# A change to a kernel

A Trainium2 kernel in raw Bass. Each change is traced through the code before it is run; then its result is given, and at the end why.

## The inputs

From the reference program:

~~~python
kernel_name = 'mk_flamingo_gated_d1_seqx_r4_a3a7af'
~~~

The reference program's inputs, by name, type and shape:

~~~text
x: float32 [16, 256, 256]
ctx_1024: float32 [16, 256, 256]
g_xattn: float32 [1]
g_ffn: float32 [1]
L0_xattn_wq: float32 [256, 256]
L0_xattn_wk: float32 [256, 256]
L0_xattn_wv: float32 [256, 256]
L0_ffn_Wg: float32 [8, 256]
L0_ffn_W1: float32 [8, 704, 256]
L0_ffn_W2: float32 [8, 704, 256]
L0_ffn_W3: float32 [8, 256, 704]
~~~

## The kernel

This version passes the check below. Parts that the changes do not touch are left out, as marked.

~~~python
from contextlib import ExitStack
import numpy as np
import concourse.bass as bass
from concourse import mybir
ALU = mybir.AluOpType
ACT = mybir.ActivationFunctionType
F32 = mybir.dt.float32
BF16 = mybir.dt.bfloat16
F16 = mybir.dt.float16
I32 = mybir.dt.int32
U32 = mybir.dt.uint32
AX_X = mybir.AxisListType.X
P = 128
EPS = 1e-5
TOP_K = 2
ONE = 1 << 23
XN_EXP = 11
def gated_cross_attention_and_experts(nc, x, ctxT, g_xattn, g_ffn, wqT, wkT, wv, WgT, W1T, W2T, W3T, out):
    B, S, D = x.shape
    E = WgT.shape[1]
    H = W3T.shape[0]
    T = B * S
    KD = D // P
    KT = S // P
    NT = T // P
    KH, KF = 6, 4
# ... lines 27 to 29 left out
    ROW = D + 16
    W_AT, ID_AT = D, D + E
    RING = 8
    REGION = T + P
    MOE_TILES = (TOP_K * T + E * (P - 1)) // P
    BANK = 512
    ARENA = 6656
    PLAN = 5120
    assert S == KT * P and D == KD * P and KT == 2 and KD == 2 and E == 8 and HB <= BANK and B % 2 == 0
    assert sum(HC) == H and KF * P <= BANK and RING % 2 == 0
# ... lines 40 to 45 stand in the diff
    out_v = out[0:T].rearrange("(b t p) d -> b p t d", p=P, t=KT)
    W1_v = W1T.rearrange("(c p) (e h) -> p c e h", p=P, e=E)
    W2_v = W2T.rearrange("(c p) (e h) -> p c e h", p=P, e=E)
    W3_v = W3T[0:KF * P].rearrange("(k p) e d -> p k e d", p=P)
    W3_w = W3T[KF * P:H].rearrange("(k p) e d -> p k e d", p=HL)
    xs = nc.dram_tensor("rows_by_expert", (E * REGION, ROW), F32, kind="Internal").ap()
    with ExitStack() as ctx:
        def sb(name, shape, dt=F32):
            return ctx.enter_context(nc.sbuf_tensor(name, shape, dt))
        def sem(name):
            return ctx.enter_context(nc.semaphore(name))
        psum = ctx.enter_context(nc.psum_tensor("psum", [P, 8, BANK], F32))
        bank = [psum[:, i, :] for i in range(8)]
        arena = ctx.enter_context(nc.sbuf_tensor("arena", [P, ARENA], F32))
        def carve(at, shape, rows=P):
# ... lines 61 to 67 left out
        w1 = [sb(f"w1_{n}", [P, KD, E * H], F16) for n in ("hi", "lo")]
        w2 = [sb(f"w2_{n}", [P, KD, E * H], F16) for n in ("hi", "lo")]
        w3 = [sb(f"w3_{n}", [P, KH, E * D], F16) for n in ("hi", "lo")]
        wg = [sb(f"wg_{n}", [P, KD, E], F16) for n in ("hi", "lo")]
        w12_in = sb("w12_in", [P, 2, KD, H])
# ... lines 73 to 79 stand in the diff
        wk_t = carve(5632, [KD, D])
        wv_s = sb("wv_s", [P, KD, D])
        wg_s = sb("wg_s", [P, KD, E])
        qk = sb("qk", [P, KD, D])
        ident = sb("ident", [P, P])
        ident16 = sb("ident16", [P, P], F16)
        ones_f = sb("ones_f", [P, P])
        before = sb("before", [P, P], BF16)
        ones = sb("ones", [P, P], BF16)
        neg_half = sb("neg_half", [P, 4])
        iota_e = sb("iota_e", [P, E])
        region_of = sb("region_of", [P, E])
        token = sb("token", [P, NT], I32)
# ... lines 93 to 96 left out
        tanh_g = sb("tanh_g", [P, 2])
        xa = sb("xa", [P, RING * KT, D])
        xn2r = sb("xn2r", [P, 2, KT, ROW])
        xn2f = carve(0, [KT, D])
        ctx_s = carve(1024, [2, KD, S])
        stats = sb("stats", [P, 2, 4, 6])
# ... lines 103 to 108 stand in the diff
        v_s = carve(4096, [2, KT, D])
# ... lines 110 to 123 stand in the diff
        place = sb("place", [P, KT, E])
        placed = sb("placed", [P, KT, TOP_K, E])
        slot_i = sb("slot_i", [P, 2, KT * TOP_K], I32)
        cnt = sb("cnt", [P, E])
        cnt_i = sb("cnt_i", [P, E], I32)
# ... lines 129 to 148 left out
        at = 2 * ROW + 2 * D
# ... lines 150 to 171 left out
        s_sq = sem("s_sq")
        s_ssq = sem("s_ssq")
        s_half = sem("s_half")
        s_scale = sem("s_scale")
        s_hi12 = sem("s_hi12")
        s_hi3 = sem("s_hi3")
        s_lo12 = sem("s_lo12")
        s_lo3 = sem("s_lo3")
        s_wg = sem("s_wg")
# ... lines 181 to 186 stand in the diff
        s_st1 = sem("s_st1")
        s_st2 = sem("s_st2")
        s_mv = sem("s_mv")
        s_ve = sem("s_ve")
        s_rstd = sem("s_rstd")
        s_xn1 = sem("s_xn1")
        s_xn2 = sem("s_xn2")
        s_t1 = sem("s_t1")
        s_t1_copied = sem("s_t1_copied")
        s_z = sem("s_z")
        s_z_copied = sem("s_z_copied")
        s_v = sem("s_v")
        s_v_copied = sem("s_v_copied")
        s_sc = sem("s_sc")
        s_max = sem("s_max")
# ... lines 202 to 208 stand in the diff
        s_t2 = sem("s_t2")
        s_t2_copied = sem("s_t2_copied")
        s_rt = sem("s_rt")
# ... lines 212 to 218 stand in the diff
        s_seen = sem("s_seen")
        s_rank = sem("s_rank")
        s_place = sem("s_place")
        s_placed = sem("s_placed")
        s_slot = sem("s_slot")
        s_scat = [sem(f"s_scat{k}") for k in range(2)]
# ... lines 225 to 250 left out
        t1_ps = bank[0].rearrange("p (c s) -> p c s", c=KD)
        z_ps = bank[1].rearrange("p (c s) -> p c s", c=KD)
        v_ps = bank[2].rearrange("p (t d) -> p t d", t=KT)
        sc_ps = bank[3].rearrange("p (t s) -> p t s", t=KT)
        pt_ps = bank[4].rearrange("p (t s) -> p t s", t=KT)
        o_ps = bank[5].rearrange("p (t d) -> p t d", t=KT)
        t2_ps = bank[6].bitcast(F16).rearrange("p (h c s) -> p h c s", h=2, c=KD)
        rt_ps = bank[7][:, 0:KT * E]
        rank_ps = bank[7][:, 64:64 + KT * E]
        cnt_ps = bank[7][:, 128:128 + E]
        ssq_ps = bank[7][:, 192:194]
# ... lines 262 to 266 left out
        def at_least(eng, s, v):
            if not (isinstance(v, int) and v <= 0):
                eng.wait_ge(s, v)
        def wait_alone(eng, s, v):
            if not (isinstance(v, int) and v <= 0):
                if not isinstance(v, int):
                    v = eng.to_reg(v)
                eng.wait_ge(s_const, CONSTS)
                eng.wait_ge(s, v)
        def x_at(i, k):
            return KT * (2 * (i % (RING // 2)) + k)
        def over_batches(eng, step):
            def peeled(n):
                step(n, n // 2, n % 2, lambda m: 0 <= m < B)
            for n in range(-2, 4):
                peeled(n)
# ... lines 283 to 299 stand in the diff
        @block.sync
        def _(sp):
            def load_x(m, i, k):
                at_least(sp, s_st1, m - 1)
                at_least(sp, s_x2st[k], 16 * (i - RING // 2 + 1))
                row = x_v[bass.ds(m, 1)].rearrange("a p t d -> (a p) t d")
                sp.dma_start(xa[:, bass.ds(x_at(i, k), KT), :], row).then_inc(s_x[k], 16)
            def load_ctx(m, k):
                at_least(sp, s_v, m - 1)
                row = ctx_v[bass.ds(m, 1)].rearrange("a p c s -> (a p) c s")
                sp.dma_start(ctx_s[:, k], row).then_inc(s_ctx[k], 16)
            def load_w12(m, e, k):
                at_least(sp, s_lo12, m - 1)
                src = (W1_v, W2_v)[k][:, :, bass.ds(e, 1), :].rearrange("p c e h -> p c (e h)")
                sp.dma_start(w12_in[:, k], src).then_inc(s_w12[k], 16)
            def load_w3(e):
                at_least(sp, s_lo3, e)
                sp.dma_start(w3_in[:, 0:KF, :], W3_v[:, :, bass.ds(e, 1), :].rearrange("p k e d -> p k (e d)")).then_inc(s_w3, 16)
                sp.dma_start(w3_in[0:HL, KF:KH, :], W3_w[:, :, bass.ds(e, 1), :].rearrange("p k e d -> p k (e d)")).then_inc(s_w3, 16)
            load_x(0, 0, 0)
            sp.dma_start(wq_t, wqT.rearrange("(c p) d -> p c d", p=P)).then_inc(s_w, 16)
            sp.dma_start(wk_t, wkT.rearrange("(c p) d -> p c d", p=P)).then_inc(s_w, 16)
            load_ctx(0, 0)
            sp.dma_start(wv_s[:], wv.rearrange("(c p) d -> p c d", p=P)).then_inc(s_w, 16)
            load_x(1, 0, 1)
            sp.dma_start(wg_s[:], WgT.rearrange("(c p) e -> p c e", p=P)).then_inc(s_w, 16)
            with nc.allow_non_contiguous_dma(reason="one gate to every partition"):
                sp.dma_start(gates[:, 0:1], g_xattn.rearrange("(a n) -> a n", a=1).to_broadcast([P, 1])).then_inc(s_gate, 16)
                sp.dma_start(gates[:, 1:2], g_ffn.rearrange("(a n) -> a n", a=1).to_broadcast([P, 1])).then_inc(s_gate, 16)
# ... lines 329 to 349 stand in the diff
                sp.dma_start(xs[bass.ds(at, P), :], zrow[:]).then_inc(s_pad, 16)
            for k in range(2):
                sp.wait_ge(s_scat[k], 16 * KT * TOP_K * (B // 2))
            sp.wait_ge(s_pad, 16 * E)
            sp.wait_ge(s_map, 1)
            def load_rows(i, k):
                at_least(sp, s_xgt, i - 1)
                at_least(sp, s_meta, i - 1)
                at = sp.value_load(row_i[0:1, bass.ds(i, 1)], min_val=0, max_val=E * REGION - P)
                sp.dma_start(xg[:, k, :], xs[bass.ds(at, P), :]).then_inc(s_xg[k], 16)
# ... lines 360 to 368 left out
            for k in range(2):
                sp.wait_ge(s_add[k], 16 * ((MOE_TILES + 1 - k) // 2))
        @block.gpsimd
        def _(pool):
            pool.memset(ident[:], 0.0).then_inc(s_pool, 1)
            pool.memset(ones[:], 1.0).then_inc(s_pool, 1)
# ... lines 375 to 390 left out
            pool.tensor_copy(ident16[:], ident[:])
            pool.iota(token[:], [[P, NT]], base=0, channel_multiplier=1)
            pool.iota(iota_e[:], [[1, E]], base=0, channel_multiplier=0, allow_small_or_imprecise_dtypes=True)
            pool.iota(region_of[:], [[REGION, E]], base=0, channel_multiplier=0, allow_small_or_imprecise_dtypes=True)
# ... lines 395 to 423 stand in the diff
            pool.wait_ge(s_dummy, 16)
            def add_rows(i, j, k):
                if k == 0:
                    if not (isinstance(i, int) and i == 0):
# ... lines 428 to 431 left out
                pool.indirect_dma_start(
                    out=out[:, :], out_offset=bass.IndirectOffsetOnAxis(ap=id_s[:, k:k + 1], axis=0),
                    in_=y_s[:, k, :], in_offset=None, compute_op=ALU.add).then_inc(s_add[k], 16)
# ... lines 435 to 442 left out
        def _(act):
            act.wait_ge(s_gate, 32)
            act.activation(tanh_g[:], gates[:], ACT.Tanh).then_inc(s_tanh, 1)
            act.wait_ge(s_qk, 1)
            act.activation(qk[:], z_ps, ACT.Copy).then_inc(s_qk_copied, 1)
            act.wait_ge(s_w, 64)
            act.activation(wg[0][:].bitcast(BF16), wg_s[:], ACT.Square,
# ... lines 450 to 461 stand in the diff
                                         accum_out=ssq[:, 0:1])
                    if k == 1:
                        wait_alone(act, s_w3, 32 * i + 32)
# ... lines 465 to 496 stand in the diff
                if on(i):
                    act.wait_ge(s_g, i + 1)
                    at_least(act, s_hmul, i)
                    act.activation(act_g, g_ps, ACT.Silu, scale=g_unscale[:, bass.ds(i, 1)]).then_inc(s_silu, 1)
                if on(i - 1):
                    act.wait_ge(s_ht, i)
                    act.activation(hid_t[0][:, 0:KF, :], ht_ps[0], ACT.Copy).then_inc(s_ht_a, 1)
                    act.activation(hid_t[0][0:HL, KF:KH, :], ht_ps[1], ACT.Copy).then_inc(s_ht_a, 1)
# ... lines 505 to 508 left out
                    act.activation(y_s[:, 1 - k, :], y_ps, ACT.Copy, scale=y_scale[:, 1 - k:2 - k]).then_inc(s_y_copied, 1)
            over_moe_tiles(act, moe_step)
        @block.tensor
        def _(pe):
# ... lines 513 to 520 left out
            pe.wait_ge(s_sq, 1)
            pe.matmul(ssq_ps[:, 0:1], ones_f[:], ssq[:, 0:1], start=True, stop=True).then_inc(s_ssq, 1)
# ... lines 523 to 527 left out
            def product(dst, left, right):
                for t in range(2):
                    for c in range(2):
                        ins = pe.matmul(dst[:, t, :], left[:, c, t * P:(t + 1) * P], right[:, c, :],
                                        start=(c == 0), stop=(c == 1))
                return ins
            def step(n, i, k, on):
                if on(n):
                    pe.wait_ge(s_ctx[k], 16 * i + 16)
                    at_least(pe, s_z_copied, n)
# ... lines 538 to 564 stand in the diff
                            for c in range(KD):
# ... lines 566 to 581 stand in the diff
                    turn(t1_ps, xn1[:, 1 - k], KT, KD).then_inc(s_t1, 1)
            over_batches(pe, step)
            pe.wait_ge(s_seen, B)
            pe.wait_ge(s_place, B)
            pe.matmul(cnt_ps, ones[:], seen[:, 0, 0, :], start=True, stop=True).then_inc(s_cnt, 1)
            pe.wait_ge(s_lo12, 2 * E)
            pe.wait_ge(s_lo3, E)
# ... lines 589 to 604 left out
            def moe_step(i, j, k, on):
                if on(i):
# ... lines 607 to 609 left out
                    to_hidden(g_ps, w1, e, k).then_inc(s_g, 1)
                if on(i - 1):
                    pe.wait_ge(s_h, i)
                    at_least(pe, s_ht_b, 2 * i - 2)
                    for c in range(KH):
                        dst = ht_ps[0][:, c, :] if c < KF else ht_ps[1][:, c - KF, :]
# ... lines 616 to 620 left out
                if on(i):
                    at_least(pe, s_hmul, i)
                    to_hidden(u_ps, w2, e, k).then_inc(s_u, 1)
                if on(i - 1):
# ... lines 625 to 627 left out
                    for q, (h_part, w_part) in enumerate(PARTS):
                        for c in range(KH):
                            ins = pe.matmul(y_ps, hid_t[h_part][0:HC[c], c, :], w3[w_part][0:HC[c], c, bass.ds(e1 * D, D)],
                                            start=(q == 0 and c == 0), stop=(q == 2 and c == KH - 1))
                    ins.then_inc(s_y, 1)
            over_moe_tiles(pe, moe_step)
        @block.vector
# ... lines 635 to 734 stand in the diff
                    dve.wait_ge(s_place, m + 1)
                    for c in range(TOP_K):
                        ins = dve.tensor_tensor(placed[:, :, c, :], hot[:, :, c, :], place[:], ALU.mult)
# ... lines 738 to 775 stand in the diff
                plan[0] += 1
                ins.then_inc(s_plan, 1)
                dve.wait_ge(s_plan, plan[0])
            dve.wait_ge(s_cnt, 1)
# ... lines 780 to 795 left out
            link(dve.tensor_tensor(tile_row, tile_row, tile_off, ALU.add))
            link(dve.tensor_scalar(is_over, iota_i[:], tile_end[:, E - 1:E], None, ALU.is_ge))
            link(dve.tensor_scalar(tile_off[0:1], tile_row[0:1], -float(P), pad_f[0:1, E - 1:E], ALU.mult, ALU.add))
            link(dve.tensor_tensor(tile_off[0:1], tile_off[0:1], is_over[0:1], ALU.mult))
# ... lines 800 to 805 stand in the diff
                                   iota_e[:].unsqueeze(1).to_broadcast([P, MOE_TILES, E]), ALU.is_equal))
            link(dve.tensor_tensor(past_n, is_past, w_unscale[:, 0, :].bitcast(F32).unsqueeze(1).to_broadcast([P, MOE_TILES, E]), ALU.mult))
            dve.tensor_reduce(g_unscale[:], past_n, AX_X, ALU.add).then_inc(s_map, 1)
            link(dve.tensor_tensor(y_unscale[:], is_past, unscale_y[:].unsqueeze(1).to_broadcast([P, MOE_TILES, E]), ALU.mult))
            def take_rows(i, k):
                dve.wait_ge(s_xgt, i + 1)
                dve.tensor_copy(xg_t[:, k], xgt_ps).then_inc(s_xgt_copied, 1)
                dve.tensor_tensor(wsel[:, k], xg[:, k, W_AT:W_AT + E],
                                  y_unscale[:, bass.ds(i, 1), :].rearrange("p a e -> p (a e)"), ALU.mult).then_inc(s_wsel, 1)
                dve.wait_ge(s_wsel, i + 1)
                dve.tensor_reduce(wsum[:, k:k + 1], wsel[:, k], AX_X, ALU.add)
            def moe_step(i, j, k, on):
                if on(i - 1):
                    for h in range(2):
                        dve.wait_ge(s_ht_a, 2 * i - 1 + h)
                        rows, cols = (P, slice(0, KF)) if h == 0 else (HL, slice(KF, KH))
                        dve.tensor_tensor(hid_t[1][0:rows, cols, :], ht_ps[h], hid_t[0][0:rows, cols, :], ALU.subtract).then_inc(s_ht_b, 1)
                if on(i + 1):
                    take_rows(i + 1, 1 - k)
                if on(i):
# ... lines 826 to 828 left out
                    dve.tensor_tensor(hid, u_ps, act_g, ALU.mult).then_inc(s_hmul, 1)
# ... lines 830 to 835 left out
                    dve.tensor_scalar(h_exp[:], h_cap[:].bitcast(I32), 255 * ONE, None, ALU.bitwise_and).then_inc(s_hexp, 1)
                    dve.wait_ge(s_hexp, i + 1)
                    dve.tensor_scalar(h_scale[:], h_exp[:], -1.0, 268.0 * ONE, ALU.mult, ALU.add)
                    dve.tensor_scalar(h_unscale[:], h_exp[:], -14.0 * ONE, None, ALU.add).then_inc(s_hscale, 1)
                    dve.wait_ge(s_hscale, i + 1)
                    dve.tensor_scalar(hid, hid, h_scale[:].bitcast(F32), None, ALU.mult).then_inc(s_h, 1)
# ... lines 842 to 875 left out
~~~

## The check

Each version is built for the chip and then run in the instruction-level simulator with its race detector on. The run must end, and the outputs must be finite and agree with the reference within bounds. A version can fail by a data race, a semaphore race, a deadlock, NaN or inf, wrong values, a read of memory that it has not written, or a refusal by the build. The simulator fills memory that was never written with NaN and refuses most reads of bytes that still belong to an earlier tile.

## Change 1, to the kernel above

~~~diff
--- before.py
+++ after.py
@@ -40,6 +40,7 @@
     assert E * 2 == B
     PARTS = [(0, 0), (1, 0), (0, 1)]
     CONSTS = 2
+    UNROLL = 4
     ch = [sum(HC[:c]) for c in range(KH)]
     x_v = x.rearrange("b (t p) d -> b p t d", p=P)
     ctx_v = ctxT.rearrange("b (c p) s -> b p c s", p=P)
@@ -73,7 +74,8 @@
         w3_in = sb("w3_in", [P, KH, D])
         ssq = sb("ssq", [P, 2])
         rt_unscale = sb("rt_unscale", [P, 1], I32)
-        half_exp = sb("half_exp", [P, 2], I32)
+        rt_half = sb("rt_half", [P, 1], I32)
+        halves = sb("halves", [P, 3, E], I32)
         w_scale = sb("w_scale", [P, 2], I32)
         w_unscale = sb("w_unscale", [P, 3, E], I32)
         wq_t = carve(5120, [KD, D])
@@ -103,6 +105,8 @@
         mv = sb("mv", [P, 2, 4, 2])
         var_eps = sb("var_eps", [P, 2, 4])
         rstd = sb("rstd", [P, 2, 4])
+        neg_mean = sb("neg_mean", [P, 2, 4])
+        shift = sb("shift", [P, 2, 4])
         xn1 = carve(2048, [2, KT, D])
         xn1_t = carve(3072, [KD, S])
         z_s = carve(3584, [KD, S])
@@ -110,14 +114,11 @@
         nmax = sb("nmax", [P, 2, KT])
         probs = carve(5120, [KT, S])
         sums = sb("sums", [P, 2, KT])
-        rsum = sb("rsum", [P, KT])
         oscale = sb("oscale", [P, KT])
         probs_t = carve(5632, [KT, S])
         xn2_t = carve(6144, [512]).bitcast(F16).rearrange("p (h c s) -> p h c s", h=2, c=KD)
-        rscore = sb("rscore", [P, KT, E])
         top8 = sb("top8", [P, KT, 8])
         idx8 = sb("idx8", [P, KT, 8], U32)
-        idx_f = sb("idx_f", [P, KT, TOP_K])
         hot = sb("hot", [P, KT, TOP_K, E])
         mask = sb("mask", [P, KT, E], BF16)
         seen = sb("seen", [P, 2, 2, E], BF16)
@@ -181,6 +182,8 @@
         s_pool = sem("s_pool")
         s_x2st = [sem(f"s_x2st{k}") for k in range(2)]
         s_xf = sem("s_xf")
+        s_xh = sem("s_xh")
+        s_pow = sem("s_pow")
         s_dummy = sem("s_dummy")
         s_x = [sem(f"s_x{k}") for k in range(2)]
         s_ctx = [sem(f"s_ctx{k}") for k in range(2)]
@@ -202,7 +205,6 @@
         s_exp = sem("s_exp")
         s_pt = sem("s_pt")
         s_pt_copied = sem("s_pt_copied")
-        s_rsum = sem("s_rsum")
         s_oscale = sem("s_oscale")
         s_pv = sem("s_pv")
         s_x2 = sem("s_x2")
@@ -212,7 +214,6 @@
         s_rcopy = sem("s_rcopy")
         s_top = sem("s_top")
         s_idx = sem("s_idx")
-        s_idxf = sem("s_idxf")
         s_hot = sem("s_hot")
         s_mask = sem("s_mask")
         s_seen1 = sem("s_seen1")
@@ -283,17 +284,19 @@
             with eng.Fori(2, B // 2 - 1) as i:
                 for k in range(2):
                     step(2 * i + k, i, k, lambda m: True)
-            for n in range(B - 2, B + 2):
+            for n in range(B - 2, B + 3):
                 peeled(n)
-        def over_moe_tiles(eng, step):
+        def over_moe_tiles(eng, step, before=lambda i, n: None):
             def peeled(i):
+                before(i, 1)
                 step(i, i // 2, i % 2, lambda m: 0 <= m < MOE_TILES)
-            first, last = 4, MOE_TILES - 2 - MOE_TILES % 2
+            first, last = 4, (MOE_TILES - 1) // UNROLL * UNROLL
             for i in range(-1, first):
                 peeled(i)
-            with eng.Fori(first // 2, last // 2) as j:
-                for k in range(2):
-                    step(2 * j + k, j, k, lambda m: True)
+            with eng.Fori(first // UNROLL, last // UNROLL) as r:
+                before(UNROLL * r, UNROLL)
+                for u in range(UNROLL):
+                    step(UNROLL * r + u, UNROLL // 2 * r + u // 2, u % 2, lambda m: True)
             for i in range(last, MOE_TILES + 1):
                 peeled(i)
         block = ctx.enter_context(nc.Block())
@@ -329,21 +332,25 @@
             load_w12(0, 0, 0)
             sp.wait_ge(s_const, CONSTS)
             sp.dma_start(out[T:T + P, :], zrow[:, 0:D]).then_inc(s_dummy, 16)
-            def step(m, i, k, x_on=True, more=True):
-                if x_on:
-                    load_x(m + 2, i + 1, k)
-                if more:
-                    load_ctx(m + 1, 1 - k)
+            load_x(2, 1, 0)
+            load_x(3, 1, 1)
+            load_ctx(1, 1)
+            def step(m, i, k, on):
+                if on(m + 4):
+                    load_x(m + 4, i + 2, k)
+                if on(m + 2):
+                    load_ctx(m + 2, k)
+                if on(m + 1):
                     load_w12(m + 1, i + k, 1 - k)
                 if k == 0:
                     load_w3(i)
             for m in range(6):
-                step(m, m // 2, m % 2)
-            with sp.Fori(3, E - 1) as i:
+                step(m, m // 2, m % 2, lambda m: True)
+            with sp.Fori(3, B // 2 - 2) as i:
                 for k in range(2):
-                    step(2 * i + k, i, k)
-            for k in range(2):
-                step(B - 2 + k, E - 1, k, False, k == 0)
+                    step(2 * i + k, i, k, lambda m: True)
+            for m in range(B - 4, B):
+                step(m, m // 2, m % 2, lambda m: m < B)
             sp.wait_ge(s_pad_at, 1)
             for e in range(E):
                 at = sp.value_load(pad_i[0:1, e:e + 1], min_val=e * REGION, max_val=e * REGION + T)
@@ -395,29 +402,34 @@
             pool.iota(iota_i[:], [[1, MOE_TILES]], base=0, channel_multiplier=0,
                       allow_small_or_imprecise_dtypes=True).then_inc(s_const, CONSTS)
             def step(n, i, k, on):
-                a, b = (0 if on(n - 1) else 2), (4 if on(n + 2) else 2)
-                if a < b:
-                    wait_alone(pool, s_mv, n + 3)
-                if on(n - 1):
-                    ins = pool.tensor_scalar(var_eps[:, k, 0:2], mv[:, k, 0:2, 1], EPS, 2.0 ** (-2 * XN_EXP), ALU.add, ALU.mult)
-                if on(n + 2):
-                    ins = pool.tensor_scalar(var_eps[:, k, 2:4], mv[:, k, 2:4, 1], EPS, None, ALU.add)
-                if a < b:
-                    ins.then_inc(s_ve, 1)
-                    pool.wait_ge(s_ve, n + 3)
-                    pool.tensor_tensor(rstd[:, k, a:b], var_eps[:, k, a:b], neg_half[:, a:b], ALU.pow).then_inc(s_rstd, 1)
-                if on(n - 1):
-                    pool.wait_ge(s_xf, n)
-                    pool.tensor_tensor(xn2r[:, 1 - k, :, D // 2:D].bitcast(F16), xn2f,
-                                       xn2r[:, 1 - k, :, 0:D // 2].bitcast(F16), ALU.subtract).then_inc(s_xn2, 1)
-                if on(n - 2):
-                    wait_alone(pool, s_slot, n - 1)
+                if on(n - 2):
+                    pool.wait_ge(s_xh, n - 1)
+                    pool.wait_ge(s_xf, n - 1)
+                    pool.tensor_tensor(xn2r[:, k, :, D // 2:D].bitcast(F16), xn2f,
+                                       xn2r[:, k, :, 0:D // 2].bitcast(F16), ALU.subtract).then_inc(s_xn2, 1)
+                if on(n - 3):
+                    wait_alone(pool, s_slot, n - 2)
                     for t in range(KT):
                         for c in range(TOP_K):
                             col = t * TOP_K + c
                             pool.indirect_dma_start(
-                                out=xs[:, :], out_offset=bass.IndirectOffsetOnAxis(ap=slot_i[:, k, col:col + 1], axis=0),
-                                in_=xn2r[:, k, t, :], in_offset=None).then_inc(s_scat[k], 16)
+                                out=xs[:, :], out_offset=bass.IndirectOffsetOnAxis(ap=slot_i[:, 1 - k, col:col + 1], axis=0),
+                                in_=xn2r[:, 1 - k, t, :], in_offset=None).then_inc(s_scat[1 - k], 16)
+                a, b = (0 if on(n - 1) else 2), (4 if on(n + 2) else 2)
+                if a < b:
+                    if on(n):
+                        pool.wait_ge(s_xn1, n + 1)
+                    wait_alone(pool, s_mv, n + 3)
+                if on(n - 1):
+                    pool.tensor_scalar(var_eps[:, k, 0:2], mv[:, k, 0:2, 1], EPS, 2.0 ** (-2 * XN_EXP), ALU.add, ALU.mult)
+                if on(n + 2):
+                    pool.tensor_scalar(var_eps[:, k, 2:4], mv[:, k, 2:4, 1], EPS, None, ALU.add)
+                if a < b:
+                    pool.tensor_scalar(neg_mean[:, k, a:b], mv[:, k, a:b, 0], -1.0, None, ALU.mult).then_inc(s_ve, 1)
+                    pool.wait_ge(s_ve, n + 3)
+                    pool.tensor_tensor(rstd[:, k, a:b], var_eps[:, k, a:b], neg_half[:, a:b], ALU.pow).then_inc(s_pow, 1)
+                    pool.wait_ge(s_pow, n + 3)
+                    pool.tensor_tensor(shift[:, k, a:b], neg_mean[:, k, a:b], rstd[:, k, a:b], ALU.mult).then_inc(s_rstd, 1)
             over_batches(pool, step)
             for k in range(2):
                 pool.wait_ge(s_x2st[k], 16 * (B // 2))
@@ -450,12 +462,57 @@
                            accum_out=ssq[:, 0:1]).then_inc(s_sq, 1)
             act.wait_ge(s_scale, 1)
             act.activation(wg[0][:], wg_s[:], ACT.Copy, scale=w_scale[:, 0:1].bitcast(F32)).then_inc(s_wg, 1)
+            def norm(dst, at, t, col):
+                return act.activation(dst, xa[:, bass.ds(at + t, 1), :].rearrange("p a d -> p (a d)"), ACT.Identity,
+                                      scale=rstd[:, col[0], col[1] + t:col[1] + t + 1], bias=shift[:, col[0], col[1] + t:col[1] + t + 1])
             def step(n, i, k, on):
+                if on(n - 2) or on(n + 1):
+                    wait_alone(act, s_rstd, n + 2)
+                if on(n - 2):
+                    if not (isinstance(n, int) and n < 3):
+                        wait_alone(act, s_xn2, n - 2)
+                    for t in range(KT):
+                        ins = norm(xn2f[:, t, :], x_at(i - 1, k), t, (1 - k, 0))
+                    ins.then_inc(s_xf, 1)
                 if on(n):
                     act.wait_ge(s_z, n + 1)
                     act.activation(z_s, z_ps, ACT.Copy).then_inc(s_z_copied, 1)
+                if on(n + 1):
+                    if not (isinstance(n, int) and n < 1):
+                        wait_alone(act, s_t1, n)
+                    for t in range(KT):
+                        ins = norm(xn1[:, 1 - k, t, :], x_at(i + k, 1 - k), t, (1 - k, 2))
+                    ins.then_inc(s_xn1, 1)
+                if on(n):
                     act.wait_ge(s_v, n + 1)
-                    act.activation(v_s[:, k], v_ps, ACT.Copy).then_inc(s_v_copied, 1)
+                    act.activation(v_s[:, k], v_ps, ACT.Copy, scale=tanh_g[:, 0:1]).then_inc(s_v_copied, 1)
+                if on(n - 1):
+                    act.wait_ge(s_pt, n)
+                    act.activation(probs_t, pt_ps, ACT.Copy).then_inc(s_pt_copied, 1)
+                    wait_alone(act, s_scale, n + 1)
+                    e = i - 1 + k
+                    act.activation((w1, w2)[1 - k][0][:, :, bass.ds(e * H, H)], w12_in[:, 1 - k], ACT.Copy,
+                                   scale=w_scale[:, 0:1].bitcast(F32)).then_inc(s_hi12, 1)
+                if on(n - 2):
+                    act.wait_ge(s_t2, n - 1)
+                    act.activation(xn2_t, t2_ps, ACT.Copy).then_inc(s_t2_copied, 1)
+                    act.wait_ge(s_x2, n - 1)
+                    at_least(act, s_x2st[k], 16 * (i - 1))
+                    act.dma_start(out_v[bass.ds(n - 2, 1)].rearrange("a p t d -> (a p) t d"),
+                                  xa[:, bass.ds(x_at(i - 1, k), KT), :]).then_inc(s_x2st[k], 16)
+                if on(n):
+                    act.wait_ge(s_max, n + 1)
+                    for t in range(KT):
+                        ins = act.activation(probs[:, t, :], sc_ps[:, t, :], ACT.Exp, bias=nmax[:, k, t:t + 1],
+                                             accum_out=sums[:, k, t:t + 1])
+                    ins.then_inc(s_exp, 1)
+                if on(n - 1) and k == 0:
+                    act.activation(w3[0][:, :, bass.ds(e * D, D)], w3_in[:], ACT.Copy,
+                                   scale=w_scale[:, 1:2].bitcast(F32)).then_inc(s_hi3, 1)
+                if on(n + 1):
+                    act.wait_ge(s_t1, n + 2)
+                    act.activation(xn1_t, t1_ps, ACT.Copy).then_inc(s_t1_copied, 1)
+                if on(n):
                     act.wait_ge(s_w12[k], 16 * i + 16)
                     wait_alone(act, s_ssq, n + 1)
                     ins = act.activation((w1, w2)[k][0][:, :, bass.ds(i * H, H)].bitcast(BF16), w12_in[:, k], ACT.Square,
@@ -465,32 +522,6 @@
                         ins = act.activation(w3[0][:, :, bass.ds(i * D, D)].bitcast(BF16), w3_in[:], ACT.Square,
                                              accum_out=ssq[:, 1:2])
                     ins.then_inc(s_sq, 1)
-                if on(n - 1):
-                    act.wait_ge(s_pt, n)
-                    act.activation(probs_t, pt_ps, ACT.Copy).then_inc(s_pt_copied, 1)
-                if on(n - 2):
-                    act.wait_ge(s_t2, n - 1)
-                    act.activation(xn2_t, t2_ps, ACT.Copy).then_inc(s_t2_copied, 1)
-                    act.wait_ge(s_x2, n - 1)
-                    at_least(act, s_x2st[k], 16 * (i - 1))
-                    act.dma_start(out_v[bass.ds(n - 2, 1)].rearrange("a p t d -> (a p) t d"),
-                                  xa[:, bass.ds(x_at(i - 1, k), KT), :]).then_inc(s_x2st[k], 16)
-                if on(n):
-                    act.wait_ge(s_max, n + 1)
-                    for t in range(KT):
-                        ins = act.activation(probs[:, t, :], sc_ps[:, t, :], ACT.Exp, bias=nmax[:, k, t:t + 1],
-                                             accum_out=sums[:, k, t:t + 1])
-                    ins.then_inc(s_exp, 1)
-                if on(n + 1):
-                    act.wait_ge(s_t1, n + 2)
-                    act.activation(xn1_t, t1_ps, ACT.Copy).then_inc(s_t1_copied, 1)
-                if on(n):
-                    wait_alone(act, s_scale, n + 2)
-                    act.activation((w1, w2)[k][0][:, :, bass.ds(i * H, H)], w12_in[:, k], ACT.Copy,
-                                   scale=w_scale[:, 0:1].bitcast(F32)).then_inc(s_hi12, 1)
-                    if k == 1:
-                        act.activation(w3[0][:, :, bass.ds(i * D, D)], w3_in[:], ACT.Copy,
-                                       scale=w_scale[:, 1:2].bitcast(F32)).then_inc(s_hi3, 1)
             over_batches(act, step)
             act.wait_ge(s_map, 2)
             def moe_step(i, j, k, on):
@@ -538,27 +569,39 @@
                     product(z_ps, qk, ctx_s[:, k]).then_inc(s_z, 1)
                     at_least(pe, s_v_copied, n)
                     product(v_ps, ctx_s[:, k], wv_s).then_inc(s_v, 1)
-                if on(n - 1):
+                if on(n - 3):
+                    pe.wait_ge(s_seen1, n - 2)
+                    pe.wait_ge(s_rcopy, n - 2)
+                    pe.matmul(rank_ps, before[:], mask[:].rearrange("p t e -> p (t e)"), start=True, stop=False)
+                    pe.matmul(rank_ps, ones[:], seen[:, 1 - k].rearrange("p t e -> p (t e)"),
+                              start=False, stop=True).then_inc(s_rank, 1)
+                if on(n - 1):
+                    pe.wait_ge(s_sq, n + 1)
+                    w = 2 - k
+                    pe.matmul(ssq_ps[:, 0:w], ones_f[:], ssq[:, 0:w], start=True, stop=True).then_inc(s_ssq, 1)
                     pe.wait_ge(s_exp, n)
                     at_least(pe, s_pt_copied, n - 1)
                     turn(pt_ps, probs, KT, KT).then_inc(s_pt, 1)
+                if on(n):
+                    pe.wait_ge(s_z_copied, n + 1)
+                    pe.wait_ge(s_t1_copied, n + 1)
+                    product(sc_ps, xn1_t, z_s).then_inc(s_sc, 1)
                 if on(n - 2):
                     pe.wait_ge(s_xn2, n - 1)
                     at_least(pe, s_t2_copied, n - 2)
                     for h in range(2):
                         ins = turn(t2_ps[:, h], xn2r[:, k, :, h * D // 2:(h + 1) * D // 2].bitcast(F16), KT, KD, ident16)
                     ins.then_inc(s_t2, 1)
-                if on(n):
-                    pe.wait_ge(s_z_copied, n + 1)
-                    pe.wait_ge(s_t1_copied, n + 1)
-                    product(sc_ps, xn1_t, z_s).then_inc(s_sc, 1)
-                    at_least(pe, s_place, n - 2)
-                    pe.wait_ge(s_sq, n + 2)
-                    w = 1 + k
-                    pe.matmul(ssq_ps[:, 0:w], ones_f[:], ssq[:, 0:w], start=True, stop=True).then_inc(s_ssq, 1)
+                if on(n - 1):
+                    pe.wait_ge(s_pt_copied, n)
+                    pe.wait_ge(s_v_copied, n)
+                    at_least(pe, s_x2, n - 1)
+                    product(o_ps, probs_t, v_s[:, 1 - k]).then_inc(s_pv, 1)
                 if on(n - 2):
                     pe.wait_ge(s_t2_copied, n - 1)
                     at_least(pe, s_place, n - 2)
+                    if on(n - 1):
+                        pe.wait_ge(s_scale, n + 1)
                     pe.wait_ge(s_wg, 2)
                     for t in range(KT):
                         for q, (a, b) in enumerate(PARTS):
@@ -566,16 +609,6 @@
                                 ins = pe.matmul(rt_ps[:, t * E:(t + 1) * E], xn2_t[:, a, c, t * P:(t + 1) * P], wg[b][:, c, :],
                                                 start=(q == 0 and c == 0), stop=(q == 2 and c == KD - 1))
                     ins.then_inc(s_rt, 1)
-                if on(n - 1):
-                    pe.wait_ge(s_pt_copied, n)
-                    pe.wait_ge(s_v_copied, n)
-                    at_least(pe, s_x2, n - 1)
-                    product(o_ps, probs_t, v_s[:, 1 - k]).then_inc(s_pv, 1)
-                if on(n - 2):
-                    pe.wait_ge(s_seen1, n - 1)
-                    pe.matmul(rank_ps, before[:], mask[:].rearrange("p t e -> p (t e)"), start=True, stop=False)
-                    pe.matmul(rank_ps, ones[:], seen[:, k].rearrange("p t e -> p (t e)"),
-                              start=False, stop=True).then_inc(s_rank, 1)
                 if on(n + 1):
                     pe.wait_ge(s_xn1, n + 2)
                     at_least(pe, s_t1_copied, n + 1)
@@ -635,100 +668,37 @@
         def _(dve):
             dve.wait_ge(s_const, CONSTS)
             dve.wait_ge(s_tanh, 1)
-            def scales(w, n):
-                dve.tensor_scalar(half_exp[:, 0:w], ssq_ps[:, 0:w].bitcast(I32), 24, None,
+            def scales(half_exp, w, n):
+                dve.tensor_scalar(half_exp, ssq_ps[:, 0:w].bitcast(I32), 24, None,
                                   ALU.logical_shift_right).then_inc(s_half, 1)
                 dve.wait_ge(s_half, n + 2)
-                dve.tensor_scalar(w_scale[:, 0:w], half_exp[:, 0:w], -float(ONE), 203.0 * ONE, ALU.mult,
+                dve.tensor_scalar(w_scale[:, 0:w], half_exp, -float(ONE), 203.0 * ONE, ALU.mult,
                                   ALU.add).then_inc(s_scale, 1)
-            def unscale(dst, col, less):
-                return dve.tensor_scalar(dst, half_exp[:, col:col + 1], float(ONE), float((51 - less) * ONE), ALU.mult, ALU.add)
+            def unscale(dst, half_exp, less):
+                return dve.tensor_scalar(dst, half_exp, float(ONE), float((51 - less) * ONE), ALU.mult, ALU.add)
             dve.wait_ge(s_ssq, 1)
-            scales(1, -1)
-            unscale(rt_unscale[:], 0, XN_EXP)
+            scales(rt_half[:], 1, -1)
+            unscale(rt_unscale[:], rt_half[:], XN_EXP)
             dve.wait_ge(s_scale, 1)
             dve.wait_ge(s_wg, 1)
             dve.scalar_tensor_tensor(out=wg[1][:], in0=wg_s[:], scalar=w_scale[:, 0:1].bitcast(F32), in1=wg[0][:],
                                      op0=ALU.mult, op1=ALU.subtract).then_inc(s_wg, 1)
+            def tile(at, t):
+                return xa[:, bass.ds(at + t, 1), :].rearrange("p a d -> p (a d)")
             def step(n, i, k, on):
-                if on(n + 2):
-                    m = n + 2
-                    at = x_at(i + 1, k)
-                    wait_alone(dve, s_x[k], 16 * (i + 1) + 16)
-                    for t in range(KT):
-                        ins = dve.bn_stats(stats[:, k, 2 + t, :], xa[:, bass.ds(at + t, 1), :].rearrange("p a d -> p (a d)"))
-                    ins.then_inc(s_st1, 1)
-                    wait_alone(dve, s_st1, m + 1)
-                    for t in range(KT):
-                        ins = dve.bn_aggr(mv[:, k, 2 + t, :], stats[:, k, 2 + t, :])
-                    if not on(n - 1):
-                        ins.then_inc(s_mv, 1)
-                if on(n - 1):
-                    dve.wait_ge(s_exp, n)
-                    dve.reciprocal(rsum[:], sums[:, 1 - k, :]).then_inc(s_rsum, 1)
-                    dve.wait_ge(s_rsum, n)
-                    dve.tensor_scalar(oscale[:], rsum[:], tanh_g[:, 0:1], None, ALU.mult).then_inc(s_oscale, 1)
-                if on(n):
-                    dve.wait_ge(s_sc, n + 1)
-                    dve.tensor_reduce(nmax[:, k, :], sc_ps, AX_X, ALU.max, negate=True).then_inc(s_max, 1)
-                    dve.wait_ge(s_ssq, n + 2)
-                    if on(n - 2):
-                        dve.wait_ge(s_rt, n - 1)
-                    at_least(dve, s_hi12, n)
-                    scales(1 + k, n)
-                    unscale(w_unscale[:, k, bass.ds(i, 1)], 0, XN_EXP)
-                    if k == 1:
-                        unscale(w_unscale[:, 2, bass.ds(i, 1)], 1, 0)
-                if on(n - 2):
-                    m = n - 2
-                    dve.wait_ge(s_rt, m + 1)
-                    dve.tensor_scalar(rscore[:].rearrange("p t e -> p (t e)"), rt_ps, rt_unscale[:].bitcast(F32), None,
-                                      ALU.mult).then_inc(s_rcopy, 1)
-                    wait_alone(dve, s_rcopy, m + 1)
-                    for t in range(KT):
-                        ins = dve.max(top8[:, t, :], rscore[:, t, :])
-                    ins.then_inc(s_top, 1)
-                    wait_alone(dve, s_top, m + 1)
-                    for t in range(KT):
-                        ins = dve.max_index(idx8[:, t, :], top8[:, t, :], rscore[:, t, :])
-                    ins.then_inc(s_idx, 1)
-                    dve.tensor_copy(xn2r[:, k, :, ID_AT].bitcast(I32), token[:, bass.ds(KT * m, KT)])
-                    dve.wait_ge(s_idx, m + 1)
-                    dve.tensor_copy(idx_f[:], idx8[:, :, 0:TOP_K]).then_inc(s_idxf, 1)
-                    dve.wait_ge(s_idxf, m + 1)
-                    dve.tensor_tensor(hot[:].rearrange("p t c e -> p (t c) e"),
-                                      idx_f[:].rearrange("p t c -> p (t c)").unsqueeze(2).to_broadcast([P, KT * TOP_K, E]),
-                                      iota_e[:].unsqueeze(1).to_broadcast([P, KT * TOP_K, E]), ALU.is_equal).then_inc(s_hot, 1)
-                    dve.wait_ge(s_hot, m + 1)
-                    at_least(dve, s_rank, m)
-                    dve.tensor_tensor(mask[:], hot[:, :, 0, :], hot[:, :, 1, :], ALU.add).then_inc(s_mask, 1)
-                    dve.wait_ge(s_mask, m + 1)
-                    at_least(dve, s_seen, m)
-                    dve.tensor_tensor(xn2r[:, k, :, W_AT:W_AT + E], mask[:], rscore[:], ALU.mult)
-                    dve.tensor_tensor(seen[:, k, 1, :], seen[:, k, 0, :], mask[:, 0, :], ALU.add).then_inc(s_seen1, 1)
-                    dve.wait_ge(s_seen1, m + 1)
-                    dve.tensor_tensor(seen[:, 1 - k, 0, :], seen[:, k, 1, :], mask[:, 1, :], ALU.add).then_inc(s_seen, 1)
-                if on(n - 1):
-                    m = n - 1
-                    at = x_at(*((i - 1, 1) if k == 0 else (i, 0)))
-                    dve.wait_ge(s_oscale, m + 1)
-                    dve.wait_ge(s_pv, m + 1)
-                    for t in range(KT):
-                        row = xa[:, bass.ds(at + t, 1), :].rearrange("p a d -> p (a d)")
-                        ins = dve.scalar_tensor_tensor(out=row, in0=o_ps[:, t, :], scalar=oscale[:, t:t + 1], in1=row,
-                                                       op0=ALU.mult, op1=ALU.add)
-                    ins.then_inc(s_x2, 1)
-                    wait_alone(dve, s_x2, m + 1)
-                    for t in range(KT):
-                        row = xa[:, bass.ds(at + t, 1), :].rearrange("p a d -> p (a d)")
-                        ins = dve.bn_stats(stats[:, k, t, :], row)
-                    ins.then_inc(s_st2, 1)
-                    wait_alone(dve, s_st2, m + 1)
-                    for t in range(KT):
-                        ins = dve.bn_aggr(mv[:, k, t, :], stats[:, k, t, :])
-                    ins.then_inc(s_mv, 1)
-                if on(n - 2):
-                    m = n - 2
+                if on(n - 2) or on(n + 1):
+                    dve.wait_ge(s_rstd, n + 2)
+                if on(n - 2):
+                    m, at = n - 2, x_at(i - 1, k)
+                    at_least(dve, s_scat[k], 16 * KT * TOP_K * (i - 1))
+                    for t in range(KT):
+                        ins = dve.tensor_scalar(xn2r[:, k, t, 0:D // 2].bitcast(F16), tile(at, t), mv[:, 1 - k, t, 0:1],
+                                                rstd[:, 1 - k, t:t + 1], ALU.subtract, ALU.mult)
+                    ins.then_inc(s_xh, 1)
+                if on(n - 1):
+                    dve.wait_ge(s_ssq, n + 1)
+                if on(n - 3):
+                    m = n - 3
                     dve.wait_ge(s_rank, m + 1)
                     dve.tensor_tensor(place[:], rank_ps.rearrange("p (t e) -> p t e", t=KT),
                                       region_of[:].unsqueeze(1).to_broadcast([P, KT, E]), ALU.add).then_inc(s_place, 1)
@@ -738,38 +708,89 @@
                     ins.then_inc(s_placed, 1)
                     dve.wait_ge(s_placed, m + 1)
                     with nc.allow_low_precision(reason="whole numbers below 2 ** 24"):
-                        dve.tensor_reduce(slot_i[:, k, :], placed[:].rearrange("p t c e -> p (t c) e"), AX_X,
+                        dve.tensor_reduce(slot_i[:, 1 - k, :], placed[:].rearrange("p t c e -> p (t c) e"), AX_X,
                                           ALU.add).then_inc(s_slot, 1)
-                if on(n - 1) or on(n + 2):
-                    dve.wait_ge(s_rstd, n + 3)
-                if on(n - 1):
-                    m = n - 1
-                    if not (isinstance(m, int) and m < 2):
-                        dve.wait_ge(s_scat[1 - k], 16 * KT * TOP_K * (i - 1 + k))
-                    at_least(dve, s_xn2, m)
-                    for t in range(KT):
-                        row = xa[:, bass.ds(at + t, 1), :].rearrange("p a d -> p (a d)")
-                        for dst in (xn2f[:, t, :], xn2r[:, 1 - k, t, 0:D // 2].bitcast(F16)):
-                            ins = dve.tensor_scalar(dst, row, mv[:, k, t, 0:1], rstd[:, k, t:t + 1], ALU.subtract, ALU.mult)
-                    ins.then_inc(s_xf, 1)
+                if on(n - 1):
+                    e = i - 1 + k
+                    half_exp = halves[:, 1 - k:3 - 2 * k, bass.ds(e, 1)].rearrange("p m a -> p (m a)")
+                    scales(half_exp, 2 - k, n - 1)
                 if on(n + 2):
                     m = n + 2
                     at = x_at(i + 1, k)
-                    at_least(dve, s_t1, m - 1)
-                    for t in range(KT):
-                        row = xa[:, bass.ds(at + t, 1), :].rearrange("p a d -> p (a d)")
-                        ins = dve.tensor_scalar(xn1[:, k, t, :], row, mv[:, k, 2 + t, 0:1], rstd[:, k, 2 + t:3 + t],
-                                                ALU.subtract, ALU.mult)
-                    ins.then_inc(s_xn1, 1)
+                    wait_alone(dve, s_x[k], 16 * (i + 1) + 16)
+                    for t in range(KT):
+                        ins = dve.bn_stats(stats[:, k, 2 + t, :], tile(at, t))
+                    ins.then_inc(s_st1, 1)
+                    wait_alone(dve, s_st1, m + 1)
+                    for t in range(KT):
+                        ins = dve.bn_aggr(mv[:, k, 2 + t, :], stats[:, k, 2 + t, :])
+                    if not on(n - 1):
+                        ins.then_inc(s_mv, 1)
+                if on(n - 1):
+                    dve.wait_ge(s_exp, n)
+                    dve.reciprocal(oscale[:], sums[:, 1 - k, :]).then_inc(s_oscale, 1)
                 if on(n):
-                    dve.wait_ge(s_hi12, n + 1)
-                    w = (w1, w2)[k]
-                    dve.scalar_tensor_tensor(out=w[1][:, :, bass.ds(i * H, H)], in0=w12_in[:, k], scalar=w_scale[:, 0:1].bitcast(F32),
-                                             in1=w[0][:, :, bass.ds(i * H, H)], op0=ALU.mult, op1=ALU.subtract).then_inc(s_lo12, 1)
-                    if k == 1:
-                        dve.wait_ge(s_hi3, i + 1)
-                        dve.scalar_tensor_tensor(out=w3[1][:, :, bass.ds(i * D, D)], in0=w3_in[:], scalar=w_scale[:, 1:2].bitcast(F32),
-                                                 in1=w3[0][:, :, bass.ds(i * D, D)], op0=ALU.mult, op1=ALU.subtract).then_inc(s_lo3, 1)
+                    dve.wait_ge(s_sc, n + 1)
+                    dve.tensor_reduce(nmax[:, k, :], sc_ps, AX_X, ALU.max, negate=True).then_inc(s_max, 1)
+                if on(n - 1):
+                    m, at = n - 1, x_at(i - 1 + k, 1 - k)
+                    dve.wait_ge(s_oscale, m + 1)
+                    dve.wait_ge(s_pv, m + 1)
+                    for t in range(KT):
+                        ins = dve.scalar_tensor_tensor(out=tile(at, t), in0=o_ps[:, t, :], scalar=oscale[:, t:t + 1], in1=tile(at, t),
+                                                       op0=ALU.mult, op1=ALU.add)
+                    ins.then_inc(s_x2, 1)
+                if on(n - 2):
+                    r = n - 2
+                    wait_alone(dve, s_rt, r + 1)
+                    for t in range(KT):
+                        ins = dve.max(top8[:, t, :], rt_ps[:, t * E:(t + 1) * E])
+                    ins.then_inc(s_top, 1)
+                if on(n - 1):
+                    wait_alone(dve, s_x2, m + 1)
+                    for t in range(KT):
+                        ins = dve.bn_stats(stats[:, k, t, :], tile(at, t))
+                    ins.then_inc(s_st2, 1)
+                if on(n - 2):
+                    wait_alone(dve, s_top, r + 1)
+                    for t in range(KT):
+                        ins = dve.max_index(idx8[:, t, :], top8[:, t, :], rt_ps[:, t * E:(t + 1) * E])
+                    ins.then_inc(s_idx, 1)
+                if on(n - 1):
+                    wait_alone(dve, s_st2, m + 1)
+                    for t in range(KT):
+                        ins = dve.bn_aggr(mv[:, k, t, :], stats[:, k, t, :])
+                    ins.then_inc(s_mv, 1)
+                if on(n - 2):
+                    dve.tensor_copy(xn2r[:, k, :, ID_AT].bitcast(I32), token[:, bass.ds(KT * r, KT)])
+                    dve.wait_ge(s_idx, r + 1)
+                    dve.tensor_tensor(hot[:], idx8[:, :, 0:TOP_K].unsqueeze(3).to_broadcast([P, KT, TOP_K, E]),
+                                      iota_e[:].unsqueeze(1).unsqueeze(1).to_broadcast([P, KT, TOP_K, E]),
+                                      ALU.is_equal).then_inc(s_hot, 1)
+                if on(n - 1):
+                    dve.wait_ge(s_hi12, n)
+                    w = (w1, w2)[1 - k]
+                    dve.scalar_tensor_tensor(out=w[1][:, 0:1, bass.ds(e * H, H)], in0=w12_in[:, 1 - k, 0:1], scalar=w_scale[:, 0:1].bitcast(F32),
+                                             in1=w[0][:, 0:1, bass.ds(e * H, H)], op0=ALU.mult, op1=ALU.subtract)
+                if on(n - 2):
+                    dve.wait_ge(s_hot, r + 1)
+                    at_least(dve, s_rank, r)
+                    dve.tensor_tensor(mask[:], hot[:, :, 0, :], hot[:, :, 1, :], ALU.add).then_inc(s_mask, 1)
+                if on(n - 1):
+                    dve.scalar_tensor_tensor(out=w[1][:, 1:2, bass.ds(e * H, H)], in0=w12_in[:, 1 - k, 1:2], scalar=w_scale[:, 0:1].bitcast(F32),
+                                             in1=w[0][:, 1:2, bass.ds(e * H, H)], op0=ALU.mult, op1=ALU.subtract).then_inc(s_lo12, 1)
+                if on(n - 2):
+                    dve.wait_ge(s_mask, r + 1)
+                    at_least(dve, s_seen, r)
+                    dve.tensor_tensor(seen[:, k, 1, :], seen[:, k, 0, :], mask[:, 0, :], ALU.add).then_inc(s_seen1, 1)
+                    dve.scalar_tensor_tensor(out=xn2r[:, k, :, W_AT:W_AT + E], in0=rt_ps.rearrange("p (t e) -> p t e", t=KT),
+                                             scalar=rt_unscale[:].bitcast(F32), in1=mask[:], op0=ALU.mult, op1=ALU.mult).then_inc(s_rcopy, 1)
+                    dve.wait_ge(s_seen1, r + 1)
+                    dve.tensor_tensor(seen[:, 1 - k, 0, :], seen[:, k, 1, :], mask[:, 1, :], ALU.add).then_inc(s_seen, 1)
+                if on(n - 1) and k == 0:
+                    dve.wait_ge(s_hi3, i)
+                    dve.scalar_tensor_tensor(out=w3[1][:, :, bass.ds(e * D, D)], in0=w3_in[:], scalar=w_scale[:, 1:2].bitcast(F32),
+                                             in1=w3[0][:, :, bass.ds(e * D, D)], op0=ALU.mult, op1=ALU.subtract).then_inc(s_lo3, 1)
             over_batches(dve, step)
             plan = [0]
             def link(ins):
@@ -800,6 +821,8 @@
             link(dve.tensor_copy(e_i[:], tile_e[0:1]))
             dve.scalar_tensor_tensor(out=row_i[:], in0=tile_row[0:1], scalar=float(P), in1=tile_off[0:1],
                                      op0=ALU.mult, op1=ALU.add).then_inc(s_map, 1)
+            unscale(w_unscale[:, 0:2, :], halves[:, 0:2, :], XN_EXP)
+            link(unscale(w_unscale[:, 2, :], halves[:, 2, :], 0))
             link(dve.tensor_tensor(unscale_y[:], w_unscale[:, 1, :].bitcast(F32), w_unscale[:, 2, :].bitcast(F32), ALU.mult))
             link(dve.tensor_scalar(unscale_y[:], unscale_y[:], tanh_g[:, 1:2], None, ALU.mult))
             link(dve.tensor_tensor(is_past, tile_e.unsqueeze(2).to_broadcast([P, MOE_TILES, E]),
~~~

### Trace

1. The hunks in order.
- `UNROLL = 4`, used only by `over_moe_tiles`.
- `half_exp` replaced by `rt_half` [P,1] and `halves` [P,3,E]; new `neg_mean`, `shift`; `rsum`, `rscore`, `idx_f` removed.
- Semaphores `s_xh`, `s_pow` added; `s_rsum`, `s_idxf` removed.
- `over_batches` peels one more step (n = B+2); the MoE loop is unrolled by 4.
- SP: x loaded four batches ahead, ctx two ahead.
- Pool: lo subtraction at n-2, scatter at n-3, computes `shift`.
- ACT: takes over `xn2f` and `xn1` by `norm`; hi copies at n-1; `v_s` scaled by `tanh_g`.
- PE: rank at n-3, ssq at n-1, reordering within bank 7 (`rt_ps`, `rank_ps`, `ssq_ps`).
- DVE: reordered; reads `rt_ps` directly; unscales move to the plan phase.

2. Loop bounds. E = 8 gives B = 16; KT = 2 gives S = 256, T = 4096, MOE_TILES = (8192+1016)//128 = 71. `last` = 70//4*4 = 68, so Fori(1,17) covers tiles 4..67 with j = 2r+u//2 = i//2; 68..71 are peeled. The batch Fori(2,7) covers n = 4..13, where n-3 ≥ 1 and n+2 ≤ 15, so every `on` is truly in range. The SP Fori(3,6) covers m = 6..11, loading x up to 15. Bounds hold.

3. SP prologue and x ring. `load_x(2,1,0)` waits `s_st1 >= 1`, `load_x(3,1,1)` waits `s_st1 >= 2`; DVE raises these at steps -2 and -1, needing x0, x1 and `s_rstd`. `load_x(m+4, i+2, k)` waits `s_x2st[k] >= 16*(i-1)`, the store of batch m-4, the previous owner of that slot. Is ACT's `norm` of batch m-4 finished? It precedes the `s_t2_copied` copy and the store on ACT, and only reads, as the store does. DVE's `s_xh` read precedes Pool's `s_xn2`, PE's `s_t2`, and so the store. Closed by `act.wait_ge(s_t2, n - 1)`.

4. Can SP's order deadlock? Step m waits `s_st1 >= m+3` (DVE step m), `s_v >= m+1` (PE step m), `s_lo12 >= m` (DVE step m), `s_lo3 >= i` (DVE step 2i). DVE step m needs x(m+2), loaded at SP step m-2. ACT step m ends on `s_w12` of item m (SP step m-1) and, for odd m, `s_w3` (SP step m-1). Each is an earlier SP step; no cycle.

5. `s_rstd`, `s_mv`, `s_pow`. Pool step n leaves `s_rstd` = n+3 for n = -2..16. ACT and DVE step n wait n+2, Pool's step n-1, which wrote parity 1-k: columns 0:2 for batch n-2, 2:4 for batch n+1. This matches `(1 - k, 0)` and `(1 - k, 2)`. At n = 17 the wait is 19, the final value. At n = 14 to 16, a,b = 0,2.

6. Overwrite of `rstd[:, k]` and `shift[:, k]` at Pool step n. Readers are ACT step n-1 (columns 0:2, then 2:4) and DVE step n-1. `s_xn1 >= n+1` is raised by ACT step n-1's last norm. At n = 16 that wait is absent, but `s_xf >= 15` comes from ACT step 16, later still. DVE's read precedes `s_mv` of step n in its queue. `mv[:, k]` rewritten at DVE step n follows `s_rstd >= n+2`, after Pool's step n-2 reads. All ordered.

7. `xn2f` and `xn2r`. ACT writes `xn2f` after `s_xn2 >= n-2`, Pool's previous read. DVE writes the hi half of `xn2r[:, k]` after `s_scat[k] >= 64*(i-1)`: at n = 4 that is 64, batch 0's four scatters issued at Pool step 3 on `s_scat[0]`. PE's transpose of batch n-4 precedes its rank, place and scatter. The scatter of batch n-3 waits `s_slot >= n-2` (DVE step n), after step n-1's ID and weight writes; `s_rcopy` reaches it through PE's rank wait. `slot_i[:, 1-k]` rewritten at DVE step n was read by the scatter of step n-2, which DVE step n-1 waited for on `s_scat`. Covered.

8. Bank 7 within PE step n. Rank write waits `s_seen1`, `s_rcopy >= n-2`: the last DVE read of `rt_ps` in step n-1. The ssq matmul follows; DVE reads nothing there until `s_ssq >= n+1`, which covers both. At n = 17, 18 only `s_rank` is needed. The rt write waits `s_place >= n-2` and `s_scale >= n+1`.

9. The counts of `s_ssq`. The prologue matmul makes it 1, as `dve.wait_ge(s_ssq, 1)` shows. In the passing code step n's matmul made it n+2 and DVE waited n+2 for item n. Now item n-1 is summed at PE step n: step 1 makes it 2, step n makes it n+1. DVE waits n+1: right. `scales(..., n-1)` waits `s_half >= n+1` and leaves `s_scale` = n+1; ACT and PE wait n+1. Right. PE waits `s_sq >= n+1`, ACT step n-1's Square. Right.

10. ACT's Square for item n waits `s_ssq >= n+1`, PE step n's read of `ssq`; that matmul and PE's waits ahead of it need ACT and DVE step n-1 and SP's load of ctx, all from earlier steps. No cycle. At n = 0 the wait is 1, the prologue.

11. Step 1 with no rank: the ssq matmul at PE step 1 and 2 has no `s_rcopy` wait. DVE's earlier bank 7 read: at step 1, the prologue `scales`; ACT's `s_scale >= 1` precedes `s_sq` = 2, so ordered. At step 2, DVE step 1's `scales` read; ACT step 1 waits `s_scale >= 2` before its Square, `s_sq` = 3. Ordered.

12. `w_scale` overwrite at DVE step n (`scales`). Readers: ACT step n-1's hi12 and hi3 copies, and DVE's lo ops. DVE step n-1 waited `s_hi12 >= n-1`, and for even n-1 `s_hi3`. Those waits precede in DVE's queue, and the lo ops are covered by the `s_half` wait in `scales`, whose increment is on a DVE instruction issued after them. At n = 1 the prologue reader `wg[0]` is covered by `s_wg >= 1`. The hi3 copy has no own wait but follows `s_scale >= n+1` on ACT. Its target was last written by the Square of step n-1; `s_sq`→`s_ssq`→`s_scale` orders it. Closed.

13. `halves` slices. k = 1: `0:1`, e = i, W1. k = 0: `1:3`, e = i-1, W2 and W3, w = 2. All 24 entries are written by step 16 before the plan reads them; `s_half` was waited. The unlinked first `unscale` precedes a linked one on the FIFO DVE queue.

14. `mask`, `seen`, `hot`, `top8`. `hot` for batch n-2 is written at DVE step n after `placed` of batch n-3 was waited at the start of step n; `placed` reads `hot` of batch n-3, written at step n-1. Right. `mask` waits `s_rank >= r`. `seen[:, 1-k, 0]` is read by rank of batch n-3, covered by the same wait. `seen[:, 1-k]` in rank is batch n-3's parity.

15. `sums`, `oscale`, `v_s`, `probs`. `sums[:, k]` at ACT step n follows `s_max >= n+1`, after DVE's step n-1 reciprocal. Exp rewrites `probs` after `s_pt >= n`. `v_s[:, k]` at step n was read by PV at PE step n-1, before `s_v` = n+1. `tanh_g` was written on ACT, and the scale read has no `s_tanh` wait on ACT. The chain DVE `s_tanh` → `s_scale` → `act.wait_ge(s_scale, 1)` orders it. Gate folded into v gives the same product.

16. PE cycle: rt waits `s_scale` (early DVE step n); DVE later waits `s_sc`, `s_pv`, `s_rt` in PE's order. ACT waits `s_z`, `s_t1 >= n`, `s_v`, `s_pt`, `s_t2`; `s_t2` needs Pool's `s_xn2`, first in Pool step n. `s_x2 >= n-1` is from step n-1. Acyclic.

17. Operands. `max`, `max_index` take one PSUM tensor; `is_equal` takes U32 indices below 8, exact in fp32. Whether the builder accepts these forms the Trainium skill does not say. The final `cnt_ps` write waits `s_place >= 16`, the last bank 7 read.

18. No fault is found. The riskiest access is the bank 7 ssq and rank writes against DVE's direct `rt_ps` reads, closed by `pe.wait_ge(s_rcopy, n - 2)`. The forecast is a pass.

Verdict before the run: it passes the check (chance of passing: 72 in 100).

### Result

The version passed the check.

## Why change 1 passed

A near version failed with a data race:

~~~text
PsumBankConflict: PSUM bank conflict (core 0): PE WRITE(psum) and the earlier DVE READ(psum) both use PSUM bank 7, partitions 0-31, and nothing orders them: the earlier instruction is DVE instruction #60 and engine PE is only synchronized with DVE instructions through #59.
[cut]
~~~

From that version to this one:

~~~diff
--- before.py
+++ after.py
@@ -572,9 +572,9 @@
                 if on(n - 3):
                     pe.wait_ge(s_seen1, n - 2)
+                    pe.wait_ge(s_rcopy, n - 2)
                     pe.matmul(rank_ps, before[:], mask[:].rearrange("p t e -> p (t e)"), start=True, stop=False)
                     pe.matmul(rank_ps, ones[:], seen[:, 1 - k].rearrange("p t e -> p (t e)"),
                               start=False, stop=True).then_inc(s_rank, 1)
                 if on(n - 1):
-                    at_least(pe, s_rcopy, n - 2)
                     pe.wait_ge(s_sq, n + 1)
                     w = 2 - k
~~~

The tightest place is PSUM bank 7, which holds `rt_ps`, `rank_ps` and `ssq_ps`. The change drops `rscore`, so the last DVE read of `rt_ps` in a step is now the `scalar_tensor_tensor` into `xn2r[:, k, :, W_AT:W_AT + E]`, which raises `s_rcopy`. It is issued right after the instruction that raises `s_seen1`, so `pe.wait_ge(s_seen1, n - 2)` orders PE only up to the instruction before it. The added `pe.wait_ge(s_rcopy, n - 2)` ahead of the rank matmuls closes the gap: at PE step 3 it needs 1, raised for batch 0 in DVE step 2. It also covers the ssq matmul that follows.

The near version had this wait only in the `on(n - 1)` block, after the rank matmuls. Its message names bank 7, a PE write and a DVE read, with PE synchronized through #59 and the read at #60: one instruction short, and counting DVE's printed instructions (4 in the prologue, then 4, 4, 5 and 16 in steps -2 to 1, then step 2) makes #59 the `s_seen1` instruction and #60 the `s_rcopy` one. The columns differ (0:16 against 64:80), but the Trainium skill, "PSUM — Partial Sum Buffer", states that two engines on one bank and quadrant collide whatever the address, and the message agrees. In the earlier kernel the only `rt_ps` read stood before `s_seen1`. The simulator pass settles nothing about the chip (not run).

The trace in hindsight. Step 8 decided it: it put the last DVE read of `rt_ps` behind `s_rcopy >= n-2`.

Step 6 is right on "At n = 16 that wait is absent, but `s_xf >= 15`": Pool writes `rstd[:, k, 0:2]` at step 16 and waits `s_xf >= 15` from ACT step 16, which follows step 15's norms, so this holds; no count is wrong. Step 4 is right in its count: "`s_lo3 >= i` (DVE step 2i)" holds, since DVE step 2i raises it to i.

Step 16 relies on `s_pt` and `s_t2`, raised on `turn`, whose body is left out. The pass settles step 17's doubt: the build accepts `max` and `max_index` on PSUM and `is_equal` on U32 indices.

To carry over. When a read of a shared PSUM bank moves later in an engine's queue, check that the first matmul writing any columns of that bank waits, directly or through another engine, on the semaphore of that last read or of a later compute instruction in that queue, not on one raised an instruction earlier.
